# A change to a kernel

A Trainium2 kernel in raw Bass. Each change is traced through the code before it is run; then its result is given, and at the end why.

## The inputs

The reference program's inputs, by name, type and shape:

~~~text
x: float32 [16, 128, 1024]
ctx_4096: float32 [16, 128, 1024]
L0_ffn_A: float32 [8, 16, 1024]
L0_ffn_B: float32 [8, 1024, 16]
L0_ffn_Wr: float32 [8, 1024]
L0_ffn_br: float32 [8]
~~~

## The kernel

This version passes the check below.

~~~python
from contextlib import ExitStack
import numpy as np
import concourse.bass as bass
from concourse import mybir
from concourse.alu_op_type import AluOpType as ALU
FP32 = mybir.dt.float32
FP32R = mybir.dt.float32r
ACT = mybir.ActivationFunctionType
AX = mybir.AxisListType
NSEQ, L, D = 16, 128, 1024
GW = 512
NT = GW // 128
NG = NSEQ * D // GW
HEADS, RANK = 8, 16
HR = HEADS * RANK
LOWN = HR + HEADS
DC = D // 128
GAIN = float(HEADS) * 32.0 / RANK
TOPK = int(2 * np.log(L))
EPS = 1e-5
NEG = -3.0e38
SLOTS = 4
FIRST = 4
LOOPS = 6
SETS = ["F", "G", "Gv", "C1", "C2", "D1", "D2", "D3", "D4", "I"]
def dft_matrices():
    n = np.arange(L)
    even = np.outer(np.arange(1, 64), n) * (2 * np.pi / L)
    odd = np.outer(2 * np.arange(64) + 1, n) * (np.pi / L)
    alt = (-1.0) ** n
    F = np.concatenate([np.ones((1, L)), np.cos(even), alt[None], -np.sin(even)])
    G = np.concatenate([np.cos(odd), -np.sin(odd)])
    Gv = G.copy()
    Gv[:, L - 1] -= G.sum(1)
    C1 = np.concatenate([np.ones((1, L)), 2 * np.cos(even), alt[None], 2 * np.cos(even)]) / L
    zero = np.zeros((1, L))
    C2 = np.concatenate([zero, 2 * np.sin(even), zero, -2 * np.sin(even)]) / L
    D1 = C1 / 2
    D2 = -C2 / 2
    D2[0] = 0.5
    D3 = np.concatenate([np.cos(odd), np.cos(odd)]) / L
    D4 = np.concatenate([-np.sin(odd), np.sin(odd)]) / L
    mats = dict(F=F.T, G=G.T, Gv=Gv.T, C1=C1, C2=C2, D1=D1, D2=D2, D3=D3, D4=D4, I=np.eye(L))
    return np.ascontiguousarray(np.concatenate([mats[k] for k in SETS], 1).astype(np.float32))
def build(nc, x, ctx, A, B, Wr, br, mats, out):
    es = ExitStack()
    with es:
        def sb(name, shape, dtype=FP32):
            return es.enter_context(nc.sbuf_tensor(name, shape, dtype))
        def ps(name, shape):
            return es.enter_context(nc.psum_tensor(name, shape, FP32))
        def sem(name):
            return es.enter_context(nc.semaphore(name))
        M_sb = sb("M_sb", [128, len(SETS) * L])
        M = {k: M_sb[:, i * L:(i + 1) * L] for i, k in enumerate(SETS)}
        SPLIT = ["F", "G", "Gv"]
        Mhl = [sb(f"M{p}", [128, len(SPLIT) * L], FP32R) for p in ("hi", "lo")]
        MS = {k: [m[:, i * L:(i + 1) * L] for m in Mhl] for i, k in enumerate(SPLIT)}
        X = sb("X", [128, NSEQ * D])
        CTX = [sb(f"CTX{i}", [128, D]) for i in range(2)]
        Chl = [[sb(f"C{p}{i}", [128, GW], FP32R) for p in ("hi", "lo")] for i in range(2)]
        q = [sb(f"q{i}", [128, GW]) for i in range(2)]
        K = [sb(f"K{i}", [128, GW]) for i in range(SLOTS)]
        Ks = [sb(f"Ks{i}", [128, GW]) for i in range(SLOTS)]
        V = [sb(f"V{i}", [128, GW]) for i in range(SLOTS)]
        Vs = [sb(f"Vs{i}", [128, GW]) for i in range(SLOTS)]
        QK = [sb(f"QK{i}", [128, 2, GW]) for i in range(2)]
        top8 = sb("top8", [128, NT, 8])
        ninth = sb("ninth", [128, NT, 8])
        left1 = sb("left1", [128, NT, L])
        left2 = [sb(f"left2{i}", [128, NT, L]) for i in range(2)]
        E = [sb(f"E{i}", [128, NT, L]) for i in range(2)]
        dtop = sb("dtop", [128, NT, TOPK])
        etop = sb("etop", [128, NT, TOPK])
        stop = sb("stop", [128, NT])
        lnsum = sb("lnsum", [128, NT])
        shift = [sb(f"shift{i}", [128, NT]) for i in range(2)]
        WT = [sb(f"WT{i}", [128, GW]) for i in range(2)]
        WThl = [[sb(f"WT{p}{i}", [128, GW], FP32R) for p in ("hi", "lo")] for i in range(2)]
        PW = [sb(f"PW{i}", [128, 4, GW]) for i in range(2)]
        x2 = [sb(f"x2{i}", [128, D]) for i in range(2)]
        xT = [sb(f"xT{i}", [128, GW]) for i in range(2)]
        ABT = sb("ABT", [128, DC, LOWN])
        BT = sb("BT", [128, D])
        BThl = [sb(f"BT{p}", [128, D], FP32R) for p in ("hi", "lo")]
        pw = [p[:, :, :].rearrange("p (a b) c -> p a (b c)", a=2) for p in PW]
        A_sb, W_sb = pw[0][:, 0, :], pw[0][0:HEADS, 1, :]
        B_sb = pw[1][:, 0, :].rearrange("p (h c r) -> p h c r", h=HEADS, r=RANK)
        B_by = pw[1][:, 1, :].rearrange("p (c h r) -> p c h r", h=HEADS, r=RANK)
        br_sb = sb("br_sb", [128, HEADS])
        amean = sb("amean", [128, 2])
        consts = sb("consts", [128, 3])
        ast = sb("ast", [128, 2, 6])
        st1 = sb("st1", [128, 2, 6])
        mv1 = [sb(f"mv1{i}", [128, 2]) for i in range(2)]
        nm1 = sb("nm1", [128, 2])
        rs1 = [sb(f"rs1{i}", [128, 2]) for i in range(2)]
        st2 = sb("st2", [128, 2, 6])
        mv2 = sb("mv2", [128, 2])
        ve2 = sb("ve2", [128, 1])
        rs2 = sb("rs2", [128, 1])
        lraw = sb("lraw", [128, HEADS])
        lg = sb("lg", [128, HEADS])
        lmax = sb("lmax", [128, 1])
        le = sb("le", [128, HEADS])
        lsum = sb("lsum", [128, 1])
        lrec = sb("lrec", [128, 1])
        sc = sb("sc", [128, HEADS])
        z = sb("z", [128, HEADS, RANK])
        ffn = sb("ffn", [128, D])
        zThl = [sb(f"zT{p}", [128, 128], FP32R) for p in ("hi", "lo")]
        pKV = ps("pKV", [128, GW])
        pQ = ps("pQ", [128, GW])
        pC = ps("pC", [128, NT, L])
        pT = ps("pT", [128, GW])
        pWc = ps("pWc", [128, GW])
        pWn = ps("pWn", [128, GW])
        pO = ps("pO", [128, GW])
        pL = ps("pL", [128, GW])
        pLow, pZ = pL[:, 0:LOWN], pL[:, 256:384]
        d_mat, d_w = sem("d_mat"), sem("d_w")
        d_x = [sem(f"d_x{i}") for i in range(2)]
        d_ctx = [sem(f"d_ctx{i}") for i in range(2)]
        d_ks = [sem(f"d_ks{i}") for i in range(SLOTS)]
        d_vs = [sem(f"d_vs{i}") for i in range(SLOTS)]
        d_out = sem("d_out")
        t_setup, t_K, t_Q, t_V, t_C, t_WT, t_Wc, t_Wn, t_O, t_XT, t_low, t_zT, t_F = (
            sem("t_" + n) for n in "setup K Q V C WT Wc Wn O XT low zT F".split())
        a_setup, a_q, a_K, a_V, a_etop, a_ln, a_E, a_left, a_F, a_WT, a_WThi, a_Chi, a_XT, a_le, a_zT = (
            sem("a_" + n) for n in "setup q K V etop ln E left F WT WThi Chi XT le zT".split())
        v_setup, v_stat, v_stats, v_QK, v_top, v_left1, v_nine, v_left2, v_dtop, v_stop, v_shift0, v_shift = (
            sem("v_" + n) for n in "setup stat stats QK top left1 nine left2 dtop stop shift0 shift".split())
        v_PW, v_x2, v_st, v_mv2, v_lraw, v_lmax, v_lg, v_lrec, v_sc, v_z, v_zTlo, v_BT, v_M, v_prep, v_init, v_apart = (
            sem("v_" + n) for n in "PW x2 st mv2 lraw lmax lg lrec sc z zTlo BT M prep init apart".split())
        g_B, g_Clo, g_WTlo, g_out, g_setup, g_rsa, g_rs1, g_W, g_rsb, g_rs2 = (sem("g_" + n) for n in "B Clo WTlo out setup rsa rs1 W rsb rs2".split())
        block = es.enter_context(nc.Block())
        class At:
            def __init__(self, j, off):
                self.j, self.off = j, off
                self.half = off % 2
                self.r2, self.r4 = off % 2, off % 4
                self.seq_r2 = off // 2 % 2
            def __sub__(self, lag):
                return At(self.j, self.off - lag)
            def exists(self):
                return not isinstance(self.j, int) or 0 <= SLOTS * self.j + self.off < NG
            def count(self, each=1, more=0):
                return self.j * (SLOTS * each) + ((self.off + 1) * each + more)
            def seqs(self, each=1, more=0):
                return self.j * (SLOTS // 2 * each) + ((self.off // 2 + 1) * each + more)
            def turns(self, each):
                return self.j * each + (self.off // SLOTS + 1) * each
            def seq(self):
                return self.j * (SLOTS // 2) + self.off // 2
            def col(self, half=0):
                return self.j * (SLOTS // 2 * D) + (self.off // 2 * D + half * GW)
        def wait(eng, semaphore, value):
            if not isinstance(value, int) or value > 0:
                eng.wait_ge(semaphore, value)
        def wait_apart(eng, semaphore, value):
            wait(eng, semaphore, value)
            if not isinstance(value, int):
                eng.sem_inc(v_apart, 1)
        def split_product(bank, left, right):
            (lh, ll), (rh, rl) = left, right
            nc.tensor.matmul(bank, lh, rh, start=True, stop=False)
            nc.tensor.matmul(bank, lh, rl, start=False, stop=False)
            return nc.tensor.matmul(bank, ll, rh, start=False, stop=True)
        def slots(eng, one_slot, setup={}):
            for s in range(-1, FIRST):
                if s in setup:
                    setup[s]()
                one_slot(At(0, s))
            with eng.Fori(0, LOOPS) as j:
                for k in range(SLOTS):
                    one_slot(At(j, FIRST + k))
            for s in range(FIRST, NG + 4 - SLOTS * LOOPS):
                one_slot(At(LOOPS, s))
        cols = [slice(h * GW, (h + 1) * GW) for h in range(2)]
        tiles = [slice(t * 128, (t + 1) * 128) for t in range(NT)]
        @block.sync
        def _(sp):
            sp.dma_start(X[:, 0:D], x[0]).then_inc(d_x[0], 16)
            sp.dma_start(M_sb[:, :], mats).then_inc(d_mat, 16)
            sp.dma_start(CTX[0][:, :], ctx[0]).then_inc(d_ctx[0], 16)
            sp.dma_start(X[:, D:2 * D], x[1]).then_inc(d_x[1], 16)
            sp.dma_start(CTX[1][:, :], ctx[1]).then_inc(d_ctx[1], 16)
            sp.dma_start(A_sb, A.rearrange("h r d -> (h r) d")).then_inc(d_w, 16)
            sp.dma_start(W_sb, Wr).then_inc(d_w, 16)
            sp.dma_start(br_sb[:, :], br.partition_broadcast(128)).then_inc(d_w, 16)
            sp.dma_start(B_sb.rearrange("p h c r -> p h (c r)"),
                         B.rearrange("h (p c) r -> p h (c r)", p=128)).then_inc(d_w, 16)
            def slot(s):
                if s.exists():
                    r = s.r4
                    wait(sp, a_K, s.count())
                    sp.dma_start(Ks[r][1:64, :], K[r][65:128, :]).then_inc(d_ks[r], 16)
                    sp.dma_start(Ks[r][64:128, :], K[r][0:64, :]).then_inc(d_ks[r], 16)
                    sp.dma_start(Ks[r][0:1, :], CTX[s.seq_r2][127:128, cols[s.half]]).then_inc(d_ks[r], 16)
                    wait(sp, a_V, s.count())
                    sp.dma_start(Vs[r][0:64, :], V[r][64:128, :]).then_inc(d_vs[r], 16)
                    sp.dma_start(Vs[r][64:128, :], V[r][0:64, :]).then_inc(d_vs[r], 16)
                nxt = s - (-4)
                if s.half == 1 and s.exists() and nxt.exists():
                    r = s.seq_r2
                    sp.dma_start(X[:, bass.ds(nxt.col(), D)],
                                 x[bass.ds(nxt.seq(), 1)].rearrange("a p d -> (a p) d")).then_inc(d_x[r], 16)
                    for g in (s - 1, s):
                        wait(sp, d_ks[g.r4], g.turns(48))
                    sp.dma_start(CTX[r][:, :],
                                 ctx[bass.ds(nxt.seq(), 1)].rearrange("a p d -> (a p) d")).then_inc(d_ctx[r], 16)
                e = s - 4
                if e.half == 1 and e.exists():
                    wait(sp, g_out, e.seqs(2))
                    sp.dma_start(out[bass.ds(e.seq(), 1)].rearrange("a p d -> (a p) d"),
                                 X[:, bass.ds(e.col(), D)]).then_inc(d_out, 16)
            slots(sp, slot)
            sp.wait_ge(d_out, 16 * NSEQ)
        @block.tensor
        def _(pe):
            mm = nc.tensor.matmul
            def weights():
                pe.wait_ge(v_setup, 1)
                for u in range(DC // 2):
                    bank = (pT, pO)[u % 2]
                    wait(pe, a_setup, u - 1)
                    for c in (2 * u, 2 * u + 1):
                        at, to = slice(c * 128, (c + 1) * 128), c % 2 * LOWN
                        nc.tensor.transpose(bank[:, to:to + HR], A_sb[:, at], M["I"])
                        last = nc.tensor.transpose(bank[:, to + HR:to + LOWN], W_sb[:, at],
                                                   M["I"][0:HEADS, 0:HEADS])
                    last.then_inc(t_setup, 1)
                pe.wait_ge(g_B, 1)
                for u in range(2):
                    bank = (pT, pO)[u]
                    wait(pe, a_setup, DC // 2 + u - 1)
                    for c in range(4):
                        last = nc.tensor.transpose(bank[:, tiles[c]], B_by[:, 4 * u + c, :, :].rearrange("p h r -> p (h r)"),
                                                   M["I"])
                    last.then_inc(t_setup, 1)
                wait(pe, a_setup, DC // 2 + 2)
                pe.wait_ge(v_BT, 2)
            def slot(s):
                c, g, h, e = s - 1, s - 2, s - 3, s - 4
                if e.exists():
                    wait(pe, v_x2, e.count())
                    for t in range(NT):
                        at = e.half * GW + t * 128
                        last = nc.tensor.transpose(pO[:, tiles[t]], x2[e.seq_r2][:, at:at + 128], M["I"])
                    last.then_inc(t_XT, 1)
                if s.exists():
                    ctx_halves = [m[:, :] for m in Chl[s.r2]]
                    wait(pe, g_Clo, s.count())
                    wait(pe, a_V, s.count(1, -1))
                    split_product(pKV[:, :], MS["F"], ctx_halves).then_inc(t_K, 1)
                if c.exists():
                    wait(pe, v_QK, c.count(2))
                    wait(pe, a_E, c.count(2, -2))
                    for t in range(NT):
                        mm(pC[:, t, :], QK[c.r2][:, 0, tiles[t]], M["C1"], start=True, stop=False)
                        last = mm(pC[:, t, :], QK[c.r2][:, 1, tiles[t]], M["C2"], start=False, stop=True)
                    last.then_inc(t_C, 1)
                if g.exists():
                    wait(pe, g_W, g.count(2))
                    for t in range(NT):
                        last = nc.tensor.transpose(pT[:, tiles[t]], E[g.r2][:, t, :], M["I"])
                    last.then_inc(t_WT, 1)
                if e.exists():
                    wait(pe, a_XT, e.count())
                    for t in range(NT):
                        chunk = e.half * NT + t
                        last = mm(pLow, xT[e.r2][:, tiles[t]], ABT[:, chunk, :],
                                  start=(chunk == 0), stop=(chunk == DC - 1))
                    if e.half == 1:
                        last.then_inc(t_low, 1)
                if h.exists():
                    for p, name in enumerate(("D1", "D2", "D3", "D4")):
                        wait(pe, v_PW, h.count(4, p - 3))
                        last = mm(pO[:, :], M[name], PW[h.r2][:, p, :], start=(p == 0), stop=(p == 3))
                    last.then_inc(t_O, 1)
                if e.half == 1 and e.exists():
                    wait(pe, v_z, e.seqs())
                    nc.tensor.transpose(pZ, z[:, :, :].rearrange("p h r -> p (h r)"), M["I"]).then_inc(t_zT, 1)
                if s.exists():
                    wait(pe, a_q, s.count())
                    wait(pe, v_QK, s.count(2, -2))
                    mm(pQ[:, :], M["F"], q[s.r2][:, :], start=True, stop=True).then_inc(t_Q, 1)
                    wait(pe, a_K, s.count())
                    split_product(pKV[:, :], MS["Gv"], ctx_halves).then_inc(t_V, 1)
                if e.half == 1 and e.exists():
                    wait(pe, v_zTlo, e.seqs())
                    for b, bank in enumerate((pWc, pWn)):
                        split_product(bank[:, :], [m[:, :] for m in zThl], [m[:, cols[b]] for m in BThl])\
                            .then_inc(t_F, 1)
                if g.exists():
                    w_halves = [m[:, :] for m in WThl[g.r2]]
                    wait(pe, g_WTlo, g.count())
                    if e.half == 1 and e.exists():
                        wait(pe, a_F, e.seqs(2, -1))
                    split_product(pWc[:, :], MS["F"], w_halves).then_inc(t_Wc, 1)
                    if e.half == 1 and e.exists():
                        wait(pe, a_F, e.seqs(2))
                    split_product(pWn[:, :], MS["G"], w_halves).then_inc(t_Wn, 1)
            pe.wait_ge(d_mat, 16)
            pe.wait_ge(v_M, 2)
            slots(pe, slot, {2: weights})
        @block.scalar
        def _(act):
            act.preload_act_table_set("natural_log_exp_and_others")
            def weights():
                for u in range(DC // 2):
                    act.wait_ge(t_setup, u + 1)
                    act.copy(ABT[:, 2 * u:2 * u + 2, :],
                             (pT, pO)[u % 2][:, 0:2 * LOWN].rearrange("p (c n) -> p c n", c=2)).then_inc(a_setup, 1)
                for u in range(2):
                    act.wait_ge(t_setup, DC // 2 + u + 1)
                    act.copy(BT[:, :].rearrange("k (p c) -> k c p", c=DC)[:, 4 * u:4 * u + 4, :],
                             (pT, pO)[u][:, :].rearrange("k (c p) -> k c p", c=4)).then_inc(a_setup, 1)
            def slot(s):
                c, g, e, n = s - 1, s - 2, s - 4, s - (-1)
                ffn_here = e.half == 1 and e.exists()
                if e.exists():
                    wait(act, t_XT, e.count())
                    act.copy(xT[e.r2][:, :], pO[:, :]).then_inc(a_XT, 1)
                if s.exists():
                    wait(act, t_K, s.count())
                    act.copy(K[s.r4][:, :], pKV[:, :]).then_inc(a_K, 1)
                if n.exists():
                    if n.half == 0:
                        wait(act, d_ctx[n.seq_r2], n.turns(16))
                    act.copy(Chl[n.r2][0][:, :], CTX[n.seq_r2][:, cols[n.half]]).then_inc(a_Chi, 1)
                if g.exists():
                    wait(act, t_WT, g.count())
                    act.copy(WThl[g.r2][0][:, :], pT[:, :]).then_inc(a_WThi, 1)
                    act.copy(WT[g.r2][:, :], pT[:, :]).then_inc(a_WT, 1)
                if c.exists():
                    wait(act, v_dtop, c.count())
                    act.activation(etop[:, :, :], dtop[:, :, :], ACT.Exp).then_inc(a_etop, 1)
                if ffn_here:
                    wait(act, v_lg, e.seqs())
                    act.activation(le[:, :], lg[:, :], ACT.Exp, accum_out=lsum[:, :]).then_inc(a_le, 1)
                if c.exists():
                    wait(act, v_stop, c.count())
                    act.activation(lnsum[:, :], stop[:, :], ACT.Ln).then_inc(a_ln, 1)
                for u in range(2):
                    if c.exists():
                        wait(act, v_shift, c.count())
                        for t in (2 * u, 2 * u + 1):
                            last = act.activation(E[c.r2][:, t, :], pC[:, t, :], ACT.Exp,
                                                  bias=shift[c.r2][:, t:t + 1])
                        last.then_inc(a_E, 1)
                        for t in (2 * u, 2 * u + 1):
                            last = act.activation(left2[c.r2][:, t, :], left2[c.r2][:, t, :], ACT.Exp,
                                                  bias=shift[c.r2][:, t:t + 1])
                        last.then_inc(a_left, 1)
                    if u == 0 and ffn_here:
                        wait(act, t_zT, e.seqs())
                        act.copy(zThl[0][:, :], pZ).then_inc(a_zT, 1)
                if s.exists():
                    wait(act, t_V, s.count())
                    act.copy(V[s.r4][:, :], pKV[:, :]).then_inc(a_V, 1)
                if ffn_here:
                    for b in range(2):
                        wait(act, t_F, e.seqs(2, b - 1))
                        act.copy(ffn[:, cols[b]], (pWc, pWn)[b][:, :]).then_inc(a_F, 1)
                if n.exists():
                    wait(act, g_rs1, n.seqs())
                    act.activation(q[n.r2][:, :], X[:, bass.ds(n.col(n.half), GW)], ACT.Identity,
                                   bias=rs1[n.seq_r2][:, 1:2], scale=rs1[n.seq_r2][:, 0:1]).then_inc(a_q, 1)
            slots(act, slot, {2: weights})
        @block.gpsimd
        def _(pool):
            def slot(s):
                c, g, h, e, n = s - 1, s - 2, s - 3, s - 4, s - (-1)
                if n.exists():
                    hi, lo = Chl[n.r2]
                    wait(pool, a_Chi, n.count())
                    pool.tensor_tensor(lo[:, :], CTX[n.seq_r2][:, cols[n.half]], hi[:, :].bitcast(FP32),
                                       ALU.subtract).then_inc(g_Clo, 1)
                if g.exists():
                    hi, lo = WThl[g.r2]
                    wait(pool, a_WT, g.count())
                    pool.tensor_tensor(lo[:, :], WT[g.r2][:, :], hi[:, :].bitcast(FP32),
                                       ALU.subtract).then_inc(g_WTlo, 1)
                if n.half == 0 and n.exists():
                    mv, rs = mv1[n.seq_r2], rs1[n.seq_r2]
                    wait(pool, v_stats, n.seqs())
                    pool.tensor_tensor(nm1[:, 0:1], mv[:, 0:1], consts[:, 1:2], ALU.mult).then_inc(g_rsa, 1)
                    pool.tensor_tensor(nm1[:, 1:2], mv[:, 1:2], consts[:, 2:3], ALU.add).then_inc(g_rsa, 1)
                    wait(pool, g_rsa, n.seqs(3, -1))
                    pool.tensor_tensor(rs[:, 0:1], nm1[:, 1:2], consts[:, 0:1], ALU.pow).then_inc(g_rsa, 1)
                    wait(pool, g_rsa, n.seqs(3))
                    pool.tensor_tensor(rs[:, 1:2], nm1[:, 0:1], rs[:, 0:1], ALU.mult).then_inc(g_rs1, 1)
                if c.exists():
                    for u in range(2):
                        at = slice(2 * u, 2 * u + 2)
                        wait(pool, a_left, c.count(2, u - 1))
                        pool.tensor_tensor(E[c.r2][:, at, :], E[c.r2][:, at, :], left2[c.r2][:, at, :],
                                           ALU.subtract).then_inc(g_W, 1)
                if h.half == 1 and h.exists():
                    wait(pool, v_mv2, h.seqs())
                    pool.tensor_tensor(ve2[:, :], mv2[:, 1:2], consts[:, 2:3], ALU.add).then_inc(g_rsb, 1)
                    wait(pool, g_rsb, h.seqs())
                    pool.tensor_tensor(rs2[:, :], ve2[:, :], consts[:, 0:1], ALU.pow).then_inc(g_rs2, 1)
                if e.half == 1 and e.exists():
                    for b in range(2):
                        wait(pool, a_F, e.seqs(2, b - 1))
                        pool.tensor_tensor(X[:, bass.ds(e.col(b), GW)], ffn[:, cols[b]],
                                           x2[e.seq_r2][:, cols[b]], ALU.add).then_inc(g_out, 1)
            for i, value in enumerate((-0.5, -1.0, EPS)):
                pool.memset(consts[:, i:i + 1], value).then_inc(g_setup, 1)
            pool.wait_ge(g_setup, 3)
            def weights():
                pool.wait_ge(d_w, 64)
                pool.tensor_copy(B_by.rearrange("p c h r -> p h c r"), B_sb).then_inc(g_B, 1)
            slots(pool, slot, {1: weights})
        @block.vector
        def _(dve):
            def weights():
                dve.wait_ge(d_w, 64)
                done = 0
                for rows, m in ((HR, A_sb), (HEADS, W_sb)):
                    dve.bn_stats(ast[0:rows, 0, :], m[:, cols[0]]).then_inc(v_prep, 1)
                    dve.bn_stats(ast[0:rows, 1, :], m[:, cols[1]]).then_inc(v_prep, 1)
                    dve.wait_ge(v_prep, done + 2)
                    dve.bn_aggr(amean[0:rows, :], ast[0:rows, :, :]).then_inc(v_prep, 1)
                    dve.wait_ge(v_prep, done + 3)
                    dve.tensor_scalar(m[:, :], m[:, :], amean[0:rows, 0:1], None, ALU.subtract).then_inc(v_prep, 1)
                    done += 4
                    dve.wait_ge(v_prep, done)
                dve.memset(lmax[:, :], 0.0).then_inc(v_setup, 1)
            def split_matrices():
                dve.wait_ge(d_mat, 16)
                n = len(SPLIT) * L
                dve.tensor_copy(Mhl[0][:, :], M_sb[:, 0:n]).then_inc(v_M, 1)
                dve.wait_ge(v_M, 1)
                dve.tensor_tensor(Mhl[1][:, :], M_sb[:, 0:n], Mhl[0][:, :].bitcast(FP32), ALU.subtract)\
                    .then_inc(v_M, 1)
            def split_B():
                dve.wait_ge(a_setup, DC // 2 + 2)
                dve.tensor_copy(BThl[0][:, :], BT[:, :]).then_inc(v_BT, 1)
                dve.wait_ge(v_BT, 1)
                dve.tensor_tensor(BThl[1][:, :], BT[:, :], BThl[0][:, :].bitcast(FP32), ALU.subtract).then_inc(v_BT, 1)
            def slot(s):
                c, h, e, n = s - 1, s - 3, s - 4, s - (-1)
                ffn_here = e.half == 1 and e.exists()
                stats_here = n.half == 0 and n.exists()
                if h.exists():
                    r = h.r4
                    wait(dve, t_Wc, h.count())
                    dve.tensor_tensor(PW[h.r2][:, 0, :], pWc[:, :], K[r][:, :], ALU.mult).then_inc(v_PW, 1)
                    dve.tensor_tensor(PW[h.r2][:, 1, :], pWc[:, :], Ks[r][:, :], ALU.mult).then_inc(v_PW, 1)
                    wait(dve, t_Wn, h.count())
                    wait(dve, a_V, h.count())
                    dve.tensor_tensor(PW[h.r2][:, 2, :], pWn[:, :], V[r][:, :], ALU.mult).then_inc(v_PW, 1)
                    wait(dve, d_vs[r], h.turns(32))
                    dve.tensor_tensor(PW[h.r2][:, 3, :], pWn[:, :], Vs[r][:, :], ALU.mult).then_inc(v_PW, 1)
                if c.exists():
                    wait_apart(dve, t_C, c.count())
                    for t in range(NT):
                        dve.max(top8[:, t, :], pC[:, t, :]).then_inc(v_top, 1)
                    wait_apart(dve, v_top, c.count(NT))
                    for t in range(NT):
                        dve.match_replace(left1[:, t, :], top8[:, t, :], pC[:, t, :], NEG).then_inc(v_left1, 1)
                    wait(dve, v_left1, c.count(NT))
                    dve.reduce_max(ninth[:, :, 0:1], left1[:, :, :], AX.X).then_inc(v_nine, 1)
                    wait_apart(dve, v_nine, c.count())
                    dve.tensor_tensor(dtop[:, :, 0:8], top8[:, :, :], top8[:, :, 0:1].broadcast_to([128, NT, 8]),
                                      ALU.subtract)
                    dve.tensor_tensor(dtop[:, :, 8:9], ninth[:, :, 0:1], top8[:, :, 0:1],
                                      ALU.subtract).then_inc(v_dtop, 1)
                    for t in range(NT):
                        dve.match_replace(left2[c.r2][:, t, :], ninth[:, t, :], left1[:, t, :], NEG)\
                           .then_inc(v_left2, 1)
                    wait(dve, a_etop, c.count())
                    dve.reduce_sum(stop[:, :], etop[:, :, :], AX.X).then_inc(v_stop, 1)
                if stats_here:
                    wait(dve, d_x[n.seq_r2], n.turns(16))
                    for b in range(2):
                        dve.bn_stats(st1[:, b, :], X[:, bass.ds(n.col(b), GW)]).then_inc(v_stat, 1)
                if ffn_here:
                    wait(dve, t_low, e.seqs())
                    wait(dve, g_rs2, e.seqs())
                    dve.scalar_tensor_tensor(lraw[:, :], pLow[:, HR:LOWN], rs2[:, :], br_sb[:, :],
                                             ALU.mult, ALU.add).then_inc(v_lraw, 1)
                if ffn_here:
                    wait(dve, v_lraw, e.seqs())
                    dve.reduce_max(lmax[:, :], lraw[:, :], AX.X).then_inc(v_lmax, 1)
                    wait(dve, v_lmax, e.seqs())
                    dve.tensor_scalar(lg[:, :], lraw[:, :], lmax[:, :], None, ALU.subtract).then_inc(v_lg, 1)
                if c.exists():
                    wait(dve, a_ln, c.count())
                    dve.scalar_tensor_tensor(shift[c.r2][:, :], top8[:, :, 0], -1.0, lnsum[:, :],
                                             ALU.mult, ALU.subtract).then_inc(v_shift, 1)
                if stats_here:
                    wait_apart(dve, v_stat, n.seqs(2))
                    dve.bn_aggr(mv1[n.seq_r2][:, :], st1[:, :, :]).then_inc(v_stats, 1)
                if ffn_here:
                    wait(dve, a_le, e.seqs())
                    dve.reciprocal(lrec[:, :], lsum[:, :]).then_inc(v_lrec, 1)
                    wait(dve, v_lrec, e.seqs())
                    dve.tensor_scalar(sc[:, :], le[:, :], lrec[:, :], GAIN, ALU.mult, ALU.mult).then_inc(v_sc, 1)
                    wait(dve, v_sc, e.seqs())
                    dve.scalar_tensor_tensor(z[:, :, :], pLow[:, 0:HR].rearrange("p (h r) -> p h r", h=HEADS), rs2[:, :],
                                             sc[:, :].rearrange("p (h a) -> p h a", a=1).broadcast_to([128, HEADS, RANK]),
                                             ALU.mult, ALU.mult).then_inc(v_z, 1)
                if h.exists():
                    mine = x2[h.seq_r2][:, cols[h.half]]
                    wait(dve, t_O, h.count())
                    dve.tensor_tensor(mine, pO[:, :], X[:, bass.ds(h.col(h.half), GW)], ALU.add).then_inc(v_x2, 1)
                    wait(dve, v_x2, h.count())
                    dve.bn_stats(st2[:, h.half, :], mine).then_inc(v_st, 1)
                if ffn_here:
                    wait(dve, a_zT, e.seqs())
                    dve.tensor_tensor(zThl[1][:, :], pZ, zThl[0][:, :].bitcast(FP32), ALU.subtract).then_inc(v_zTlo, 1)
                if s.exists():
                    wait(dve, t_Q, s.count())
                    wait(dve, a_K, s.count())
                    dve.tensor_tensor(QK[s.r2][:, 0, :], pQ[:, :], K[s.r4][:, :], ALU.mult).then_inc(v_QK, 1)
                    wait(dve, d_ks[s.r4], s.turns(48))
                    dve.tensor_tensor(QK[s.r2][:, 1, :], pQ[:, :], Ks[s.r4][:, :], ALU.mult).then_inc(v_QK, 1)
                if h.half == 1 and h.exists():
                    wait_apart(dve, v_st, h.count())
                    dve.bn_aggr(mv2[:, :], st2[:, :, :]).then_inc(v_mv2, 1)
            dve.memset(ninth[:, :, :], NEG).then_inc(v_init, 1)
            dve.wait_ge(v_init, 1)
            slots(dve, slot, {0: split_matrices, 1: weights, 2: split_B})
_INS = ["x", "ctx_4096", "L0_ffn_A", "L0_ffn_B", "L0_ffn_Wr", "L0_ffn_br"]
def kernel(**inputs):
    import concourse.bacc as bacc
    from concourse.bass_utils import run_bass_kernel_spmd
    nc = bacc.Bacc("TRN2", target_bir_lowering=False, num_devices=1)
    arrays = {f"in_{n}": np.ascontiguousarray(inputs[n]) for n in _INS}
    arrays["in_mats"] = dft_matrices()
    args = [nc.dram_tensor(n, a.shape, mybir.dt.from_np(a.dtype), kind="ExternalInput").ap()
            for n, a in arrays.items()]
    out = nc.dram_tensor("out_0", (NSEQ, L, D), FP32, kind="ExternalOutput").ap()
    build(nc, *args, out)
    r = run_bass_kernel_spmd(nc, [arrays], core_ids=[0])
    return r.results[0]["out_0"]
~~~

## The check

Each version is built for the chip and then run in the instruction-level simulator with its race detector on. The run must end, and the outputs must be finite and agree with the reference within bounds. A version can fail by a data race, a semaphore race, a deadlock, NaN or inf, wrong values, a read of memory that it has not written, or a refusal by the build. The simulator fills memory that was never written with NaN and refuses most reads of bytes that still belong to an earlier tile.

## Change 1, to the kernel above

~~~diff
--- before.py
+++ after.py
@@ -20,7 +20,7 @@
 EPS = 1e-5
 NEG = -3.0e38
 SLOTS = 4
-FIRST = 4
+FIRST = 5
 LOOPS = 6
 SETS = ["F", "G", "Gv", "C1", "C2", "D1", "D2", "D3", "D4", "I"]
 def dft_matrices():
@@ -174,7 +174,7 @@
             with eng.Fori(0, LOOPS) as j:
                 for k in range(SLOTS):
                     one_slot(At(j, FIRST + k))
-            for s in range(FIRST, NG + 4 - SLOTS * LOOPS):
+            for s in range(FIRST, NG + 5 - SLOTS * LOOPS):
                 one_slot(At(LOOPS, s))
         cols = [slice(h * GW, (h + 1) * GW) for h in range(2)]
         tiles = [slice(t * 128, (t + 1) * 128) for t in range(NT)]
@@ -209,11 +209,11 @@
                         wait(sp, d_ks[g.r4], g.turns(48))
                     sp.dma_start(CTX[r][:, :],
                                  ctx[bass.ds(nxt.seq(), 1)].rearrange("a p d -> (a p) d")).then_inc(d_ctx[r], 16)
-                e = s - 4
-                if e.half == 1 and e.exists():
-                    wait(sp, g_out, e.seqs(2))
-                    sp.dma_start(out[bass.ds(e.seq(), 1)].rearrange("a p d -> (a p) d"),
-                                 X[:, bass.ds(e.col(), D)]).then_inc(d_out, 16)
+                f = s - 5
+                if f.half == 1 and f.exists():
+                    wait(sp, g_out, f.seqs(2))
+                    sp.dma_start(out[bass.ds(f.seq(), 1)].rearrange("a p d -> (a p) d"),
+                                 X[:, bass.ds(f.col(), D)]).then_inc(d_out, 16)
             slots(sp, slot)
             sp.wait_ge(d_out, 16 * NSEQ)
         @block.tensor
@@ -241,7 +241,7 @@
                 wait(pe, a_setup, DC // 2 + 2)
                 pe.wait_ge(v_BT, 2)
             def slot(s):
-                c, g, h, e = s - 1, s - 2, s - 3, s - 4
+                c, g, h, e, f = s - 1, s - 2, s - 3, s - 4, s - 5
                 if e.exists():
                     wait(pe, v_x2, e.count())
                     for t in range(NT):
@@ -267,6 +267,8 @@
                     last.then_inc(t_WT, 1)
                 if e.exists():
                     wait(pe, a_XT, e.count())
+                    if e.half == 0:
+                        wait(pe, v_zTlo, e.seqs(1, -1))
                     for t in range(NT):
                         chunk = e.half * NT + t
                         last = mm(pLow, xT[e.r2][:, tiles[t]], ABT[:, chunk, :],
@@ -278,29 +280,31 @@
                         wait(pe, v_PW, h.count(4, p - 3))
                         last = mm(pO[:, :], M[name], PW[h.r2][:, p, :], start=(p == 0), stop=(p == 3))
                     last.then_inc(t_O, 1)
-                if e.half == 1 and e.exists():
-                    wait(pe, v_z, e.seqs())
-                    nc.tensor.transpose(pZ, z[:, :, :].rearrange("p h r -> p (h r)"), M["I"]).then_inc(t_zT, 1)
+                if f.half == 1 and f.exists():
+                    wait(pe, v_zTlo, f.seqs())
+                    if h.exists():
+                        wait(pe, v_PW, h.count(4))
+                    for b, bank in enumerate((pWc, pWn)):
+                        split_product(bank[:, :], [m[:, :] for m in zThl], [m[:, cols[b]] for m in BThl])\
+                            .then_inc(t_F, 1)
                 if s.exists():
                     wait(pe, a_q, s.count())
                     wait(pe, v_QK, s.count(2, -2))
                     mm(pQ[:, :], M["F"], q[s.r2][:, :], start=True, stop=True).then_inc(t_Q, 1)
                     wait(pe, a_K, s.count())
                     split_product(pKV[:, :], MS["Gv"], ctx_halves).then_inc(t_V, 1)
-                if e.half == 1 and e.exists():
-                    wait(pe, v_zTlo, e.seqs())
-                    for b, bank in enumerate((pWc, pWn)):
-                        split_product(bank[:, :], [m[:, :] for m in zThl], [m[:, cols[b]] for m in BThl])\
-                            .then_inc(t_F, 1)
                 if g.exists():
                     w_halves = [m[:, :] for m in WThl[g.r2]]
                     wait(pe, g_WTlo, g.count())
-                    if e.half == 1 and e.exists():
-                        wait(pe, a_F, e.seqs(2, -1))
+                    if f.half == 1 and f.exists():
+                        wait(pe, a_F, f.seqs(2, -1))
                     split_product(pWc[:, :], MS["F"], w_halves).then_inc(t_Wc, 1)
-                    if e.half == 1 and e.exists():
-                        wait(pe, a_F, e.seqs(2))
+                    if f.half == 1 and f.exists():
+                        wait(pe, a_F, f.seqs(2))
                     split_product(pWn[:, :], MS["G"], w_halves).then_inc(t_Wn, 1)
+                if e.half == 1 and e.exists():
+                    wait(pe, v_z, e.seqs())
+                    nc.tensor.transpose(pZ, z[:, :, :].rearrange("p h r -> p (h r)"), M["I"]).then_inc(t_zT, 1)
             pe.wait_ge(d_mat, 16)
             pe.wait_ge(v_M, 2)
             slots(pe, slot, {2: weights})
@@ -317,8 +321,10 @@
                     act.copy(BT[:, :].rearrange("k (p c) -> k c p", c=DC)[:, 4 * u:4 * u + 4, :],
                              (pT, pO)[u][:, :].rearrange("k (c p) -> k c p", c=4)).then_inc(a_setup, 1)
             def slot(s):
-                c, g, e, n = s - 1, s - 2, s - 4, s - (-1)
-                ffn_here = e.half == 1 and e.exists()
+                c, g, e, f, n = s - 1, s - 2, s - 4, s - 5, s - (-1)
+                if f.half == 1 and f.exists():
+                    wait(act, t_zT, f.seqs())
+                    act.copy(zThl[0][:, :], pZ).then_inc(a_zT, 1)
                 if e.exists():
                     wait(act, t_XT, e.count())
                     act.copy(xT[e.r2][:, :], pO[:, :]).then_inc(a_XT, 1)
@@ -336,7 +342,7 @@
                 if c.exists():
                     wait(act, v_dtop, c.count())
                     act.activation(etop[:, :, :], dtop[:, :, :], ACT.Exp).then_inc(a_etop, 1)
-                if ffn_here:
+                if e.half == 1 and e.exists():
                     wait(act, v_lg, e.seqs())
                     act.activation(le[:, :], lg[:, :], ACT.Exp, accum_out=lsum[:, :]).then_inc(a_le, 1)
                 if c.exists():
@@ -353,16 +359,13 @@
                             last = act.activation(left2[c.r2][:, t, :], left2[c.r2][:, t, :], ACT.Exp,
                                                   bias=shift[c.r2][:, t:t + 1])
                         last.then_inc(a_left, 1)
-                    if u == 0 and ffn_here:
-                        wait(act, t_zT, e.seqs())
-                        act.copy(zThl[0][:, :], pZ).then_inc(a_zT, 1)
+                if f.half == 1 and f.exists():
+                    for b in range(2):
+                        wait(act, t_F, f.seqs(2, b - 1))
+                        act.copy(ffn[:, cols[b]], (pWc, pWn)[b][:, :]).then_inc(a_F, 1)
                 if s.exists():
                     wait(act, t_V, s.count())
                     act.copy(V[s.r4][:, :], pKV[:, :]).then_inc(a_V, 1)
-                if ffn_here:
-                    for b in range(2):
-                        wait(act, t_F, e.seqs(2, b - 1))
-                        act.copy(ffn[:, cols[b]], (pWc, pWn)[b][:, :]).then_inc(a_F, 1)
                 if n.exists():
                     wait(act, g_rs1, n.seqs())
                     act.activation(q[n.r2][:, :], X[:, bass.ds(n.col(n.half), GW)], ACT.Identity,
@@ -371,7 +374,7 @@
         @block.gpsimd
         def _(pool):
             def slot(s):
-                c, g, h, e, n = s - 1, s - 2, s - 3, s - 4, s - (-1)
+                c, g, h, f, n = s - 1, s - 2, s - 3, s - 5, s - (-1)
                 if n.exists():
                     hi, lo = Chl[n.r2]
                     wait(pool, a_Chi, n.count())
@@ -402,11 +405,11 @@
                     pool.tensor_tensor(ve2[:, :], mv2[:, 1:2], consts[:, 2:3], ALU.add).then_inc(g_rsb, 1)
                     wait(pool, g_rsb, h.seqs())
                     pool.tensor_tensor(rs2[:, :], ve2[:, :], consts[:, 0:1], ALU.pow).then_inc(g_rs2, 1)
-                if e.half == 1 and e.exists():
+                if f.half == 1 and f.exists():
                     for b in range(2):
-                        wait(pool, a_F, e.seqs(2, b - 1))
-                        pool.tensor_tensor(X[:, bass.ds(e.col(b), GW)], ffn[:, cols[b]],
-                                           x2[e.seq_r2][:, cols[b]], ALU.add).then_inc(g_out, 1)
+                        wait(pool, a_F, f.seqs(2, b - 1))
+                        pool.tensor_tensor(X[:, bass.ds(f.col(b), GW)], ffn[:, cols[b]],
+                                           x2[f.seq_r2][:, cols[b]], ALU.add).then_inc(g_out, 1)
             for i, value in enumerate((-0.5, -1.0, EPS)):
                 pool.memset(consts[:, i:i + 1], value).then_inc(g_setup, 1)
             pool.wait_ge(g_setup, 3)
@@ -442,7 +445,7 @@
                 dve.wait_ge(v_BT, 1)
                 dve.tensor_tensor(BThl[1][:, :], BT[:, :], BThl[0][:, :].bitcast(FP32), ALU.subtract).then_inc(v_BT, 1)
             def slot(s):
-                c, h, e, n = s - 1, s - 3, s - 4, s - (-1)
+                c, h, e, f, n = s - 1, s - 3, s - 4, s - 5, s - (-1)
                 ffn_here = e.half == 1 and e.exists()
                 stats_here = n.half == 0 and n.exists()
                 if h.exists():
@@ -455,6 +458,9 @@
                     dve.tensor_tensor(PW[h.r2][:, 2, :], pWn[:, :], V[r][:, :], ALU.mult).then_inc(v_PW, 1)
                     wait(dve, d_vs[r], h.turns(32))
                     dve.tensor_tensor(PW[h.r2][:, 3, :], pWn[:, :], Vs[r][:, :], ALU.mult).then_inc(v_PW, 1)
+                if f.half == 1 and f.exists():
+                    wait(dve, a_zT, f.seqs())
+                    dve.tensor_tensor(zThl[1][:, :], pZ, zThl[0][:, :].bitcast(FP32), ALU.subtract).then_inc(v_zTlo, 1)
                 if c.exists():
                     wait_apart(dve, t_C, c.count())
                     for t in range(NT):
@@ -510,9 +516,6 @@
                     dve.tensor_tensor(mine, pO[:, :], X[:, bass.ds(h.col(h.half), GW)], ALU.add).then_inc(v_x2, 1)
                     wait(dve, v_x2, h.count())
                     dve.bn_stats(st2[:, h.half, :], mine).then_inc(v_st, 1)
-                if ffn_here:
-                    wait(dve, a_zT, e.seqs())
-                    dve.tensor_tensor(zThl[1][:, :], pZ, zThl[0][:, :].bitcast(FP32), ALU.subtract).then_inc(v_zTlo, 1)
                 if s.exists():
                     wait(dve, t_Q, s.count())
                     wait(dve, a_K, s.count())
~~~

### Trace

1. Hunks in order.
   - `FIRST` 4→5, and the tail bound becomes `NG + 5 - SLOTS * LOOPS`: slot indices.
   - Sync: the `out` DMA moves from `e = s - 4` to `f = s - 5`: `X`, `g_out`, `d_out`.
   - PE: `wait(pe, v_zTlo, e.seqs(1, -1))` before `pLow` for even e. The F product moves to f, before `pQ`, with waits on `v_zTlo` and `v_PW`. The `a_F` waits move to f. The `pZ` transpose moves to the slot's end.
   - ACT: the `zThl[0]` copy moves to the start of the slot at f. The `ffn` copies move to f, before the V copy.
   - Pool: the add into `X` moves to f; it reads `ffn` and `x2[f.seq_r2]`.
   - DVE: `zThl[1]` moves to f, after the `PW` block.

2. Slot ranges. NG = 32. The prologue covers s = -1..4, the loop 5..28 (off 5..8: j=0 slots 5..8, j=5 slots 25..28), and the tail off 5..12 at j=6, which is 29..36. In the loop the smallest f is 0 and the largest n is 29. `nxt` for odd offsets reaches 20+11 = 31, sequence 15. At s=36, f=31 and `f.seqs(2)` = 32. All 16 sequences are stored, so `16 * NSEQ` is met. `r2`, `r4` and `turns` depend on off modulo 4, and j adds whole multiples of 4. No index leaves its range.

3. Could the new order deadlock? Take s=6, f=1. At the end of slot 5 PE waits `v_z` for sequence 0. DVE supplies it in slot 5, after `t_low` and `a_le`; PE issued `t_low` earlier in that slot. ACT opens slot 6 with `t_zT`, then signals `a_zT`. DVE does PW(3), which needs Wc/Wn from PE slot 5, then `zTlo`. PE in slot 6 waits `v_zTlo`, does O(3), then F. ACT waits `t_F` before the V copy, and PE issues F before Gv. No cycle. At s=36 only the f work remains, fed by `t_zT` at the end of slot 35.

4. Bank `pL`. Does `pLow` of even e collide with ACT and DVE reading `pZ` in the same slot? At s=6, e=2, `e.seqs(1,-1)` = 1, so PE waits for `zTlo` of sequence 0. DVE signals that after its `pZ` read, and the read itself waited for the ACT copy. In slot 7 the transpose into `pZ` follows `v_z`, after DVE has read `pLow`. The Trainium skill says two engines must not touch one bank and quadrant together; these waits keep them apart.

5. Banks `pWc` and `pWn`. F at s=6 overwrites Wc/Wn of g=3 from slot 5. DVE reads them in PW(3), and `v_PW, h.count(4)` = 16 covers all four. Then `a_F, f.seqs(2,-1)` = 1 guards the next `pWc`, and `a_F` = 2 guards `pWn`. At s=36 no h exists, but O(31) in slot 34 already waited for its PW. Closed.

6. `zThl`, `z` and `ffn`. `zThl[0]` is rewritten at slot 8 after `t_zT`, which PE issues behind F of slot 6. `z` is rewritten in slot 7 after `t_low` of that slot, which PE issues behind its transpose of `z` in slot 5. `ffn` is rewritten at s=8. By then ACT has passed `t_K(8)`, which needed `g_Clo` 9, posted by pool in slot 7, behind the adds of slot 6. All ordered.

7. `x2` has two buffers, chosen by `seq_r2`. Does moving pool's read one slot later leave an order against the next write? For sequence 0, pool reads `x2[0]` in `pool.tensor_tensor(X[...], ffn[:, cols[b]], x2[f.seq_r2][:, cols[b]], ALU.add)` at s=6. Sequence 2 uses `x2[0]` again: DVE writes `cols[0]` through `mine` at h=4, in slot 7. It must wait for pool's b=0 add of slot 6.

8. DVE's waits up to that write in slot 7.
   - `t_Wc`/`t_Wn` of h=4 come from PE slot 6. Their pool dependency is `g_WTlo` 5, posted early in pool slot 6.
   - `t_C` of c=6 is behind `g_Clo` 8, which is Clo(7), the first work of pool slot 6.
   - `g_rs2` = 2 for e=3 comes from h=3 in pool slot 6, still printed before the f block.
   - `t_O` of h=4 waits `v_PW`. PE reached it through `g_W, g.count(2)` = 12, with g=5: pool's c=5 work in slot 6, again before the f block.

   Every pool increment met belongs to work preceding the add.

9. Is there a path through another engine? The only waiter on `g_out` is sync, in slot 6. Its later K DMAs of slot 7 feed `d_ks` for s=7, which DVE waits on after the `x2` write; `d_vs` for h=4 came from sync slot 4. The `d_x` for n=8 and the `d_ctx` ACT waits for were issued in sync slot 5. ACT's `a_F` precedes pool's read rather than following it, and ACT's `g_rs1` wait for q(7) goes back to pool slot 5. PE waits `g_WTlo` 6, from pool slot 7, only after O(4). No edge follows the read.

10. Was the edge there before? The old read sat in pool slot 5, and PE's `g_Clo` 8 at slot 7 came from pool slot 6, behind it. The shift used up that one slot of margin. `cols[1]` is written in slot 8, behind `g_Clo` 9, so only `cols[0]` is exposed. This recurs for every sequence k with k+2 ≤ 15.

11. Weighing. Bounds, deadlock, `pL` and the Wc/Wn banks close. What remains is pool's read of `x2` `cols[0]` against DVE's write a slot later, unordered by any semaphore. In time the read probably comes first, so values could be right; a detector working from ordering should still report it. The forecast is a data race on `x2`, first at slot 7.

Verdict before the run: it fails with a data race (chance of passing: 9 in 100).

### Result

The version failed with a data race.

~~~text
RaceCondition: Single-core race (core 0)
WRITE(x20) without proper synchronization with prior op READ(x20) which is Pool instruction #55, but this WRITE is only synchronized with Pool instructions through #54.
Prior Instruction I-1639 :  PL TensorTensor out=[dt.float32@X_set:R[Pool_tmp_1644][[16384, 128], [1, 512]]] in=[dt.float32@ffn_set:[[1024, 128], [1, 512]], dt.float32@x20_set:[[1024, 128], [1, 512]]] op=AluOpType.add  update:S[g_out]++1
Current Instruction I-2227 : DVE TensorTensor out=[dt.float32@x20_set:[[1024, 128], [1, 512]]] in=[dt.float32@pO_set:[[512, 128], [1, 512]], dt.float32@X_set:R[DVE_tmp_2232][[16384, 128], [1, 512]]] op=AluOpType.add  update:S[v_x2]++1
~~~

## Trying a fix

Steps 7 to 9 find it: Pool #55 (I-1639) reads `x20`, I-2227 is DVE's `v_x2` write, synchronized only through #54. DVE needs `g_out`. Waiting after `v_mv2` also orders the last `ffn` rewrite, which step 6 proves only for slot 8.

~~~diff
--- before.py
+++ after.py
@@ -526,4 +526,6 @@
                     wait_apart(dve, v_st, h.count())
                     dve.bn_aggr(mv2[:, :], st2[:, :, :]).then_inc(v_mv2, 1)
+                if f.half == 1 and f.exists():
+                    wait(dve, g_out, f.seqs(2))
             dve.memset(ninth[:, :, :], NEG).then_inc(v_init, 1)
             dve.wait_ge(v_init, 1)
~~~

Slot 6 now waits for `g_out` 2 before DVE's slot 7 write. Slot 34 waits for 30, so `v_zTlo`, F and `t_F` of slot 36 order ACT's `ffn` rewrite behind Pool. The new risk is deadlock, but `v_mv2`, which Pool needs before its adds, is posted first, and PE's F needs only earlier DVE work. Counts in the loop start at 2. An unseen tail race remains the main doubt. Chance of passing: 88 in 100.

The patched version passed the check.

The run confirms that the one wait closes the reported race without a deadlock; its cover for `ffn` was not tested alone, and no chip ran the patched version. It cures the fault but adds more order than needed: DVE's slot 7 `PW` and `top8` work waits for both adds, and the wait at s=36 guards nothing. Waits just before the `x2` write and ACT's `ffn` copies would keep that overlap.

## Why change 1 failed

A write must be ordered by semaphores after a prior read of the same bytes on another engine, directly or through other engines. The Trainium skill's architecture page calls unsynced access by independent engines a real hazard, so a chip could add overwritten values; the slot of slack makes that depend on timing. Before the change, the Clo increment of the next Pool slot came behind the adds and carried the order to DVE.

The trace in hindsight. The forecast was right. Steps 7 to 10 decided it: the `x2` pair, `cols[0]` only, with Pool's last seen increment before the add.

Step 6 is false: "behind the adds of slot 6. All ordered." holds at s=8 but not at the last rewrite of `ffn`, s=36. There is no K(36) and no c. Pool's last increments reaching ACT come before its slot 34 adds for f=29, since `rs2` for h=31 precedes them and slot 35 gives Pool nothing. ACT's copy at f=31 is thus unordered with those reads. The trace missed this second race and the message does not report it. The patched version closes it too: DVE waits for `g_out` 30 at the end of slot 34, ahead of the `v_zTlo` of slot 36 that leads through F to ACT's copy.

Step 2 misdescribes `turns`: the code computes it from `off // SLOTS`, not from off modulo 4. Its conclusion about the ranges stands.

The result settles the doubt in step 11 about the detector.

To carry over. When a reader moves later, list for each buffer it reads the last increment of its engine that reaches the next writer, and check it follows the read. Repeat this in the drain slots, where the `exists()` guards remove the carrying waits.
